# A change to a kernel

A Trainium2 kernel in raw Bass. Each change is traced through the code before it is run; then its result is given, and at the end why.

## The inputs

From the reference program:

~~~python
kernel_name = 'mk_metaformer_d2_conv_nchw512_r4_e0ccdc'
~~~

The reference program's inputs, by name, type and shape:

~~~text
x: float32 [16, 128, 24, 24]
L0_conv_codebook: float32 [1024]
L0_conv_bias: float32 [128]
L0_ffn_Wg: float32 [128, 8]
L0_ffn_W1: float32 [8, 128, 512]
L0_ffn_W2: float32 [8, 512, 128]
L1_conv_bias: float32 [128]
L1_conv_up_filter: float32 [12]
L1_conv_down_filter: float32 [12]
L1_ffn_router_w: float32 [128, 8]
L1_ffn_w1: float32 [8, 128, 256]
L1_ffn_w2: float32 [8, 256, 128]
L1_ffn_w3: float32 [8, 128, 256]
~~~

## The kernel

This version passes the check below. Parts that the changes do not touch are left out, as marked.

~~~python
from contextlib import ExitStack, contextmanager
import numpy as np
import concourse.bass as bass
from concourse import mybir
F32 = mybir.dt.float32
F32R = mybir.dt.float32r
BF16 = mybir.dt.bfloat16
I32 = mybir.dt.int32
U32 = mybir.dt.uint32
ALU = mybir.AluOpType
ACT = mybir.ActivationFunctionType
AX = mybir.AxisListType
P = 128
IMAGES, SIDE = 16, 24
PIXELS = SIDE * SIDE
TOKENS = IMAGES * PIXELS
TILES = TOKENS // P
EXPERTS = 8
FF = 512
BLOCKS = 2 * TILES + EXPERTS
TABLE = BLOCKS + 8
REGION = TOKENS + P
SPARE = TABLE - 2 * TILES
PAY = 132
DEST, WEIGHT = P, P + 1
NORM_STEPS, PICK_STEPS, PLACE_STEPS = 3, 5, 4
CGS, CIN = 5, 26
CP = CGS * SIDE
# ... lines 29 to 32 left out
NW = SIDE * IMAGES
KLEN = TAPS * CP
WRING, NRING = 4, 3
ROWS = 5
TPX = ROWS * SIDE
QT = 5
IG = 4
IMAGE_GROUPS = IMAGES // IG
GROUPS = IMAGE_GROUPS * QT
NC = IG * P
CHOICES = 2 * IG
# ... lines 44 to 47 left out
PPX = 2 * UP
N_UP = 2 * ROWS + 4
N_DOWN = 2 * ROWS
GAIN = float(np.sqrt(2.0))
# ... lines 52 to 60 left out
def pixels(q):
    return (ROWS if q < QT - 1 else SIDE - ROWS * (QT - 1)) * SIDE
# ... lines 63 to 65 left out
def need(eng, sem, value, beat=None):
    if isinstance(value, int) and value <= 0:
        return
    eng.wait_ge(sem, value)
    if beat is not None:
        eng.sem_inc(beat, 1)
# ... lines 72 to 85 left out
class Chain:
    def __init__(self, eng, sem, base=0):
        self.eng, self.sem, self.base, self.n = eng, sem, base, 0
    def after(self, ins, beat=None):
        ins.then_inc(self.sem, 1)
        self.n += 1
        need(self.eng, self.sem, self.base + self.n, beat)
def conv0_phase(nc, io, r, xs, x):
    with ExitStack() as ctx:
        sb = lambda n, s, d=F32: ctx.enter_context(nc.sbuf_tensor(n, s, d))
        sem = ctx.enter_context(stage_semaphores(nc, ""))
        cen = sb("c0_cen", [P, NW, CIN])
        part, rstd = sb("c0_part", [P, NW]), sb("c0_rstd", [P, NW])
# ... lines 99 to 106 left out
        ps = [ctx.enter_context(nc.psum_tensor(f"c0_acc{i}", [P, 512], F32)) for i in range(4)]
# ... lines 108 to 110 left out
        (cleared, ones_set, summed, mean_ready, centred, squared, var_summed, var_ready, var_eps, std_ready, inverted, rstd_ready,
         before_ready) = (sem("c0_" + n) for n in ("cleared", "ones", "summed", "mean", "centred", "squared", "var_summed", "var",
# ... lines 113 to 119 left out
        def _(sp):
# ... lines 121 to 129 left out
        def _(pool):
            nc.gpsimd.memset(sq[LAST_P:CP, :, LAST_CIN:CIN], 0.0).then_inc(cleared, 1)
            pool.wait_ge(cleared, 1)
            nc.gpsimd.memset(nrm[:, :, :, 0:HALO, :].rearrange("p s g w t -> p (s g) w t"), 0.0).then_inc(cleared, 1)
            nc.gpsimd.memset(nrm[:, :, :, HALO + SIDE:, :].rearrange("p s g w t -> p (s g) w t"), 0.0).then_inc(cleared, 1)
            nc.gpsimd.memset(r.ones[:], 1.0).then_inc(ones_set, 1)
            pool.wait_ge(cleared, 3)
            pool.wait_ge(ones_set, 1)
            pool.wait_ge(rstd_ready, 1)
            for i in range(CIN):
                if i >= NRING:
                    pool.wait_ge(split_ready, i - NRING + 1)
                nc.gpsimd.tensor_tensor(nrm[0:CP, i % NRING, :, HALO:HALO + SIDE, :].rearrange("p g w t -> p g (w t)"),
                                        cen[0:CP, :, i].rearrange("p (g n) -> p g n", g=IMAGE_GROUPS),
                                        rstd[0:CP, :].rearrange("p (g n) -> p g n", g=IMAGE_GROUPS), ALU.mult).then_inc(normed, 1)
        @block.scalar
        def _(act):
# ... lines 147 to 153 left out
            act.dma_start(r.blank[:].rearrange("p e c -> p (e c)"), io["blank"]).then_inc(route_consts, 16)
            act.dma_start(xs[EXPERTS * REGION:, :], io["blank_rows"]).then_inc(blank_in, 16)
# ... lines 156 to 160 left out
            def high_w(i):
# ... lines 162 to 164 left out
                nc.scalar.activation(wh[0:CP, i % 2], wring[0:CP, i % WRING], ACT.Copy).then_inc(wh_ready, 1)
            def high_x(i):
                act.wait_ge(normed, i + 1)
                nc.scalar.activation(ph[0:CP, i % 2], nrm[0:CP, i % NRING], ACT.Copy).then_inc(ph_ready, 1)
            def scale_out(i):
                act.wait_ge(acc_ready, i + 1)
                acc = ps[i % 4][0:CP, 0:NW].rearrange("p (a b t) -> p a b t", b=2, t=IG)
                for odd in range(2):
                    ins = nc.scalar.activation(acc[:, :, odd, :], acc[:, :, odd, :], ACT.Identity, bias=bias[0:CP, i:i + 1],
                                               scale=osign[0:CP, (i + odd) % 2:(i + odd) % 2 + 1])
                ins.then_inc(scaled, 1)
# ... lines 176 to 178 left out
            nc.scalar.activation(rstd[0:CP], rstd[0:CP], ACT.Sqrt).then_inc(std_ready, 1)
            for i in range(2):
                high_w(i)
            act.wait_ge(cleared, 3)
# ... lines 183 to 193 left out
        def _(pe):
# ... lines 195 to 199 left out
            def variance(q):
                pe.wait_ge(var_summed, q + 1)
                nc.tensor.matmul(ps_stat[q][0:CP, Q:2 * Q], mean_w[0:CP], part[0:CP, quarter(q)], start=True, stop=True
                                 ).then_inc(var_ready, 1)
# ... lines 204 to 209 left out
            for i in range(CIN):
# ... lines 211 to 215 left out
                for n in range(3 * TAPS):
                    kw, (w, v) = n // 3, parts[n % 3]
                    ins = nc.tensor.matmul(ps[i % 4][0:CP, 0:NW], w[0:CP, h, kw * CP:(kw + 1) * CP], v[0:CP, h, :, kw:kw + SIDE, :].rearrange("p g w t -> p g (w t)"),
                                           start=n == 0, stop=n == 3 * TAPS - 1)
                ins.then_inc(acc_ready, 1)
        @block.vector
        def _(dve):
            def add_up(q):
                dve.wait_ge(x_in[q], 16)
                nc.vector.tensor_reduce(part[0:CP, quarter(q)], x[0:CP, quarter(q), :], AX.X, ALU.add).then_inc(summed, 1)
# ... lines 226 to 230 left out
            def sum_squares(q):
                if q == 0:
                    dve.wait_ge(cleared, 1)
                dve.wait_ge(squared, q + 1)
                nc.vector.tensor_reduce(part[0:CP, quarter(q)], sq[0:CP, quarter(q), :], AX.X, ALU.add).then_inc(var_summed, 1)
            def add_eps(q):
                dve.wait_ge(var_ready, q + 1)
# ... lines 238 to 246 left out
            def add_out(i):
                dve.wait_ge(scaled, i + 1)
                nc.vector.tensor_tensor(x[0:CP, :, i], ps[i % 4][0:CP, 0:NW], x[0:CP, :, i], ALU.add).then_inc(acc_free, 1)
# ... lines 250 to 268 left out
            dve.wait_ge(std_ready, 1)
            nc.vector.reciprocal(rstd[0:CP], rstd[0:CP]).then_inc(inverted, 1)
            dve.wait_ge(inverted, 1)
            nc.vector.tensor_tensor(rstd[0:CP], rstd[0:CP], check[0:CP], ALU.mult).then_inc(rstd_ready, 1)
# ... lines 273 to 285 left out
class Routing:
    def __init__(self, nc, ctx):
        sb = lambda n, s, d=F32: ctx.enter_context(nc.sbuf_tensor(n, s, d))
        self.x = sb("x", [P, GROUPS, IG, P])
        self.ident = sb("ident", [P, P])
        self.before = sb("before", [P, P], BF16)
        self.ones = sb("ones", [P, P], BF16)
        self.blank = sb("blank", [P, EXPERTS, PAY])
# ... lines 294 to 300 stand in the diff
        self.gl = sb("gl", [P, N_UP * PPX], F32R)
        self.down = sb("down", [P, N_DOWN * TPX])
class ExpertWeights:
    def __init__(self, nc, ctx, layer):
        sb = lambda n, d=F32: ctx.enter_context(nc.sbuf_tensor(f"{n}_{layer}", [P, EXPERTS * FF], d))
        self.w1h, self.w1l, self.w2 = sb("w1h", F32R), sb("w1l", F32R), sb("w2")
        self.w1f = self.w1l[:].bitcast(F32)
def weights_load(wt, eng, io, layer, w_in):
    k2 = FF // P if layer == 0 else FF // P // 2
# ... lines 310 to 320 stand in the diff
def norm_measure(m, dve, ig, q, x):
    nc, px, g = m.nc, pixels(q), QT * ig + q
    ch = Chain(dve, m.chain, NORM_STEPS * g)
    for t in range(IG):
        ins = nc.vector.bn_stats(m.stats[0:px, t, :], x[:, t, :])
    ch.after(ins, m.beat)
# ... lines 327 to 348 stand in the diff
                                     ).then_inc(m.shifted, 1)
def norm_apply_by_act(m, act, ig, q, out, x):
    px = pixels(q)
    need(act, m.shifted, QT * ig + q + 1, m.act_beat)
    for t in range(IG):
        ins = m.nc.scalar.activation(out[:, t, :], x[:, t, :], ACT.Identity, bias=m.shift[0:px, t:t + 1],
                                     scale=m.rstd[0:px, t:t + 1])
    ins.then_inc(m.applied, 1)
class Router:
    def __init__(self, nc, ctx, sem, r, layer, xs, one_table=True):
# ... lines 359 to 374 stand in the diff
            self.passed = sb("passed", [1, TABLE, EXPERTS])
            self.t_e, self.t_prev, self.t_j, self.t_f = (sb(f"tab{i}", [1, TABLE]) for i in range(4))
        self.ps_t, self.ps_l, self.ps_rank = ps("t"), ps("l"), ps("rank")
        self.scattered = [sem(f"scattered{q}") for q in range(QT)]
        (self.chain, self.pool_beat, self.xn_ready, self.turned, self.xnt_ready, self.logits_ready,
         self.picked_ready, self.gap_ready, self.exp_ready, self.rank_ready, self.slot_ready, self.counted,
         self.tail_ready, self.tails, self.cleared, self.dve_beat) = (
            sem(f"route_{n}") for n in ("chain", "pool_beat", "xn", "turned", "xnt", "logits", "picked", "gap", "exp",
                             "rank", "slot", "counted", "tail", "tails", "cleared", "dve_beat"))
# ... lines 384 to 407 stand in the diff
    px = pixels(q)
    need(act, ro.norm.applied, QT * ig + q + 1)
    ro.nc.scalar.activation(ro.xn[0:px, q, 1, :, 0:P], ro.xn[0:px, q, 0, :, 0:P], ACT.Copy).then_inc(ro.xn_ready, 1)
def route_turn(ro, pe, ig, q):
    px, g = pixels(q), QT * ig + q
    need(pe, ro.norm.applied, g + 1)
    need(pe, ro.xnt_ready, g)
    for t in range(IG):
        ins = ro.nc.tensor.transpose(ro.ps_t[:, t * P:t * P + px], ro.xn[0:px, q, 0, t, 0:P], ro.r.ident[0:px, 0:px])
    ins.then_inc(ro.turned, 1)
def route_copy_turned(ro, act, ig, q):
    px, g = pixels(q), QT * ig + q
# ... lines 420 to 423 left out
def route_logits(ro, pe, ig, q):
    px, g = pixels(q), QT * ig + q
    need(pe, ro.xnt_ready, g + 1)
    need(pe, ro.picked_ready, g)
    for t in range(IG):
        ins = ro.nc.tensor.matmul(ro.ps_l[0:px, t * EXPERTS:(t + 1) * EXPERTS], ro.xnt[:, t, 0:px],
                                    ro.r.wg[:, ro.layer, :], start=True, stop=True)
    ins.then_inc(ro.logits_ready, 1)
def route_pick(ro, dve, ig, q):
    nc, px, g = ro.nc, pixels(q), QT * ig + q
    ch = Chain(dve, ro.chain, (PICK_STEPS + PLACE_STEPS) * g)
    need(dve, ro.logits_ready, g + 1, ro.dve_beat)
    cols = lambda t: ro.ps_l[0:px, t * EXPERTS:(t + 1) * EXPERTS]
    for t in range(IG):
        ins = nc.vector.max(ro.top[0:px, t, :], cols(t))
# ... lines 439 to 449 stand in the diff
def route_exponent(ro, act, ig, q):
    px, g = pixels(q), QT * ig + q
    need(act, ro.gap_ready, g + 1)
    ro.nc.scalar.activation(ro.ex[0:px], ro.gap[0:px], ACT.Exp).then_inc(ro.exp_ready, 1)
def route_ranks(ro, pe, ig, q, tb=None):
    nc, px, g = ro.nc, pixels(q), QT * ig + q
    need(pe, ro.picked_ready, g + 1)
    if tb is not None and isinstance(ig, int) and (ig, q) == FIRST_REST:
        nc.tensor.matmul(ro.ps_rank[:, IG * EXPERTS:(IG + 1) * EXPERTS], ro.r.ones[:], ro.earlier[:], start=True, stop=True
                         ).then_inc(tb.part_counted, 1)
    out = lambda t: ro.ps_rank[0:px, t * EXPERTS:IG * EXPERTS]
    nc.tensor.matmul(out(0), ro.r.before[0:px, 0:px], ro.picked[0:px].rearrange("p t e -> p (t e)"), start=True, stop=False)
# ... lines 462 to 466 left out
def route_place(ro, dve, ig, q):
    nc, px, g = ro.nc, pixels(q), QT * ig + q
    ch = Chain(dve, ro.chain, (PICK_STEPS + PLACE_STEPS) * g + PICK_STEPS)
# ... lines 470 to 476 left out
    rank = ro.rank[0:px].rearrange("p (t e) -> p t e", e=EXPERTS).unsqueeze(2).to_broadcast([px, IG, 2, EXPERTS])
# ... lines 478 to 483 left out
def route_scatter(ro, pool, ig, q):
    px, g = pixels(q), QT * ig + q
    need(pool, ro.xn_ready, g + 1, ro.pool_beat)
    need(pool, ro.slot_ready, g + 1, ro.pool_beat)
    for t in range(IG):
        for k in range(2):
            c = 2 * t + k
            ro.nc.gpsimd.indirect_dma_start(ro.xs, bass.IndirectOffsetOnAxis(ap=ro.slot[0:px, q, c:c + 1], axis=0),
                                              ro.xn[0:px, q, k, t, :], None).then_inc(ro.scattered[q], 16)
def route_count_all(ro, pe):
    pe.wait_ge(ro.chain, (PICK_STEPS + PLACE_STEPS) * GROUPS)
    ro.nc.tensor.matmul(ro.ps_rank[:, 0:EXPERTS], ro.r.ones[:], ro.earlier[:], start=True, stop=True
                          ).then_inc(ro.counted, 1)
def route_make_table(ro, dve):
    nc, r = ro.nc, ro.r
    ch = Chain(dve, ro.chain, (PICK_STEPS + PLACE_STEPS) * GROUPS)
    dve.wait_ge(ro.counted, 1)
    ch.after(nc.vector.tensor_copy(ro.count[:], ro.ps_rank[:, 0:EXPERTS]))
    nc.vector.tensor_tensor(ro.tail_i[:], ro.count[0:1], r.region[0:1, 0:EXPERTS], ALU.add).then_inc(ro.tail_ready, 1)
# ... lines 503 to 528 left out
class Tables:
# ... lines 530 to 533 left out
    def __init__(self, nc, ctx, sem, ro, r, room):
        sb = lambda n, s, d=F32: ctx.enter_context(nc.sbuf_tensor(f"tables_{n}", s, d))
        self.nc, self.ro, self.r = nc, ro, r
        n, m = self.PART, self.TABLE_END
        self.part = (sb("wide", [1, n, EXPERTS], BF16), *(sb(k, [1, n])[:] for k in ("expert", "pack", "past", "past_e")))
        cut = lambda at, size: room[:, at:at + size]
        self.rest = (cut(0, m * EXPERTS).rearrange("p (t e) -> p t e", e=EXPERTS),
                     *(cut(m * (EXPERTS + k), m) for k in range(4)))
        self.below, self.sums = sb("below", [1, EXPERTS, EXPERTS]), sb("sums", [1, EXPERTS, EXPERTS])
        self.n_i, self.n, self.upto = sb("n_i", [1, EXPERTS], I32), sb("n", [1, EXPERTS]), sb("upto", [1, EXPERTS])
        self.done = sb("done", [1, EXPERTS + 1])
        self.chain, self.part_ready, self.rest_ready, self.part_counted = (
            sem("table_" + k) for k in ("chain", "part", "rest", "part_counted"))
        self.steps = 0
def tables_chain(tb, dve):
    ch = Chain(dve, tb.chain, tb.steps)
# ... lines 550 to 560 left out
def tables_passed(tb, dve, ch, scratch, size, at):
    wide, expert, _, _, past_e = scratch
# ... lines 563 to 566 left out
def tables_rows(tb, dve, ch, scratch, size, first, n, begin, ready):
    nc, (wide, _, _, past, past_e) = tb.nc, scratch
# ... lines 569 to 575 left out
    nc.vector.tensor_scalar(tb.r.table[:, 0, first:first + size], past[:, 0:size], float(P), None, ALU.mult).then_inc(ready, 1)
def tables_pack(tb, dve, ch, scratch, size, first, ready):
    nc, (_, expert, pack, _, _) = tb.nc, scratch
# ... lines 579 to 584 left out
    nc.vector.tensor_copy(tb.r.table[:, 1, first:first + n], pack[:, 0:n]).then_inc(ready, 1)
def tables_part(tb, dve, step):
    nc, ro, ch = tb.nc, tb.ro, tables_chain(tb, dve)
# ... lines 588 to 605 left out
def tables_rest(tb, dve, step):
    nc, ro, r, ch = tb.nc, tb.ro, tb.r, tables_chain(tb, dve)
    if step == 0:
        need(dve, ro.counted, 1)
        ch.after(nc.vector.tensor_copy(ro.count[0:1], ro.ps_rank[0:1, 0:EXPERTS]))
        nc.vector.tensor_tensor(ro.tail_i[:], ro.count[0:1], r.region[0:1, 0:EXPERTS], ALU.add).then_inc(ro.tail_ready, 1)
# ... lines 612 to 626 left out
def route_store_tail(ro, sp, e):
# ... lines 628 to 630 left out
    sp.dma_start(ro.xs[bass.ds(end, P), :], ro.r.blank[:, e, :]).then_inc(ro.tails, 16)
def route_finish(ro, pool):
    for q in range(QT):
        pool.wait_ge(ro.scattered[q], 16 * CHOICES * IMAGE_GROUPS)
def route0_phase(nc, io, r, wt, xs, c0_x, x1d):
    with ExitStack() as ctx:
        sem = ctx.enter_context(stage_semaphores(nc, "r0_"))
        ro = Router(nc, ctx, sem, r, 0, xs)
# ... lines 639 to 649 left out
        def _(sp):
            store_x(sp, 0)
            def load(ig, q):
                if q == 0:
                    sp.wait_ge(x_out[ig], 16)
                if ig:
                    sp.wait_ge(ro.norm.applied, QT * (ig - 1) + q + 1)
# ... lines 657 to 674 left out
        @block.scalar
        def _(act):
            act.wait_ge(x_out[0], 16)
            for ig in range(1, IMAGE_GROUPS):
                store_x(act, ig)
# ... lines 680 to 687 stand in the diff
            route_exponent(ro, act, *LAST)
            act.wait_ge(w_in, 32)
            nc.scalar.activation(wt.w1h[:], wt.w1f, ACT.Copy).then_inc(w_split, 1)
            act.wait_ge(g_ready, 1)
            nc.scalar.activation(r.gh[:], fa[:], ACT.Copy).then_inc(gh_ready, 1)
        @block.gpsimd
        def _(pool):
# ... lines 695 to 698 left out
        def _(pe):
# ... lines 700 to 709 left out
        def _(dve):
            def step(ig, q):
                last = before(ig, q)
                need(dve, x_in[q], 16 * CGS * (ig + 1), ro.norm.beat)
                norm_measure(ro.norm, dve, ig, q, r.x[0:pixels(q), bass.ds(QT * ig + q, 1)].rearrange("p a t c -> p (a t) c"))
# ... lines 715 to 721 stand in the diff
            route_pick(ro, dve, *LAST)
            dve.wait_ge(factors_in, 64)
            nc.vector.scalar_tensor_tensor(fa[:], fa[:], 4.0, fb[:], ALU.mult, ALU.mult).then_inc(g_ready, 1)
            route_place(ro, dve, *LAST)
            route_make_table(ro, dve)
            nc.vector.tensor_tensor(r.down[:], r.down[:], down_b[:], ALU.mult)
            dve.wait_ge(gh_ready, 1)
            nc.vector.tensor_tensor(r.gl[:], fa[:], r.gh[:].bitcast(F32), ALU.subtract)
            dve.wait_ge(w_split, 1)
            nc.vector.tensor_tensor(wt.w1l[:], wt.w1f, wt.w1h[:].bitcast(F32), ALU.subtract)
class Experts:
    U, AHEAD = 8, 7
    STEPS = BLOCKS // U
    def __init__(self, nc, sem, r, wt, layer, xs, ys, sbuf, psum, turn_b=None):
        self.nc, self.r, self.wt, self.layer, self.xs, self.ys, self.turn_b = nc, r, wt, layer, xs, ys, turn_b
        self.chunks = FF // P if layer == 0 else FF // P // 2
        self.hid = self.chunks * P
        self.xg, self.dest, self.weight, self.xh, self.xl, self.gate, self.h, self.ht, self.y = sbuf
        self.ps_x, self.ps_h, self.ps_ht, self.ps_y = psum
        self.x_in = [sem(f"x_in{s}") for s in range(self.U)]
        self.stored = [sem(f"stored{s}") for s in range(self.U)]
        (self.x_turned, self.x_split, self.h_ready, self.gated, self.hid_ready, self.h_turned, self.ht_ready, self.y_done,
         self.y_ready, self.hi_done, self.pool_beat) = (
            sem(n) for n in ("x_turned", "x_split", "h_ready", "gated", "hid_ready", "h_turned", "ht_ready", "y_done",
                             "y_ready", "hi_done", "pool_beat"))
# ... lines 747 to 763 left out
def experts_load(ex, sp, second_part=None, besides=None):
    U, AHEAD = ex.U, ex.AHEAD
    row = lambda b: sp.value_load(ex.r.table[0:1, 0, bass.ds(b, 1)], min_val=0, max_val=EXPERTS * REGION + (SPARE - 1) * P)
    def load(b, slot, again):
# ... lines 768 to 770 left out
        sp.dma_start(ex.xg[:, slot, :], ex.xs[bass.ds(start, P), :]).then_inc(ex.x_in[slot], 16)
# ... lines 772 to 781 left out
def experts_scatter(ex, pool):
    U = ex.U
# ... lines 784 to 786 left out
        ex.nc.gpsimd.indirect_dma_start(ex.ys, bass.IndirectOffsetOnAxis(ap=ex.dest[:, s:s + 1], axis=0),
                                        ex.y[:, s, :], None).then_inc(ex.stored[s], 16)
# ... lines 789 to 791 left out
def experts_multiply(ex, pe, second_part=None, room=None, before_steps=None):
# ... lines 793 to 799 left out
    def turn_x(b, s, turn_no, early):
# ... lines 801 to 805 left out
        nc.tensor.transpose(ex.ps_x[s % 2][:, 0:P], ex.xg[:, s % U, 0:P], r.ident[:]).then_inc(x_turned, 1)
# ... lines 807 to 817 left out
    def turn_h(b, s, early):
# ... lines 819 to 823 left out
        for c in range(chunks):
            ins = nc.tensor.transpose(ex.ps_ht[s % 2][:, c * P:(c + 1) * P], ex.h[:, s % 2, c * P:(c + 1) * P], r.ident[:])
        ins.then_inc(h_turned, 1)
    def second_product(b, s, w, early):
# ... lines 828 to 832 left out
        for c in range(chunks):
            ins = nc.tensor.matmul(ex.ps_y[s % 2][:, 0:P], ex.ht[:, s % 2, c * P:(c + 1) * P],
                                   wt.w2[:, bass.ds(w + c * P, P)], start=c == 0, stop=c == chunks - 1)
        ins.then_inc(y_done, 1)
# ... lines 837 to 872 left out
def experts_activate(ex, act):
    nc, U, layer = ex.nc, ex.U, ex.layer
# ... lines 875 to 885 left out
    def answer(b, s):
        act.wait_ge(ex.y_done, b + 1)
        nc.scalar.activation(ex.y[:, s % U, :], ex.ps_y[s % 2][:, 0:P], ACT.Copy,
                             scale=ex.weight[:, s % U:s % U + 1]).then_inc(ex.y_ready, 1)
    activate(0, 0, True)
    activate(1, 1, True)
    def step(it, s, first):
        b = U * it + s
        if not (first and s == 0):
# ... lines 895 to 898 left out
def experts_split(ex, dve, besides=None):
    nc, U, layer, hid = ex.nc, ex.U, ex.layer, ex.hid
    def split(b, s, turn_no, early):
        dve.wait_ge(ex.x_turned, b + 1)
        if not early:
            dve.wait_ge(ex.h_ready, b - 1)
# ... lines 905 to 911 stand in the diff
        nc.vector.tensor_tensor(ex.xl[:, i, :], ex.ps_x[i][:, 0:P], ex.xh[:, i, :].bitcast(F32), ALU.subtract
                                ).then_inc(ex.x_split, 1)
    def gate_product(b, s, early):
        dve.wait_ge(ex.gated, b + 1)
# ... lines 916 to 918 left out
        nc.vector.tensor_tensor(ex.h[:, i, :], ex.gate[:, i, :], ex.ps_h[i][:, hid:2 * hid], ALU.mult
# ... lines 920 to 923 left out
    if layer:
# ... lines 925 to 939 left out
def expert0_phase(nc, r, wt, xs, ys):
    with ExitStack() as ctx:
        sb = lambda n, s, d=F32: ctx.enter_context(nc.sbuf_tensor(f"e0_{n}", s, d))
        sem = ctx.enter_context(stage_semaphores(nc, "e0_"))
        ps = lambda n: [ctx.enter_context(nc.psum_tensor(f"e0_ps_{n}{i}", [P, 512], F32)) for i in range(2)]
        U = Experts.U
        sbuf = (sb("xg", [P, U, PAY]), sb("dest", [P, U], I32), sb("weight", [P, U]), sb("xh", [P, 2, P], F32R),
                sb("xl", [P, 2, P], F32R), None, sb("h", [P, 2, FF]), sb("ht", [P, 2, FF]), sb("y", [P, U, P]))
        ex = Experts(nc, sem, r, wt, 0, xs, ys, sbuf, (ps("x"), ps("h"), ps("ht"), ps("y")))
        block = ctx.enter_context(nc.Block())
        @block.sync
        def _(sp):
            experts_load(ex, sp)
        @block.gpsimd
        def _(pool):
            experts_scatter(ex, pool)
        @block.tensor
        def _(pe):
            experts_multiply(ex, pe)
        @block.scalar
        def _(act):
            experts_activate(ex, act)
        @block.vector
        def _(dve):
            experts_split(ex, dve)
class Answers:
    def __init__(self, nc, ctx, sem, r, ys, ring):
        self.nc, self.r, self.ring = nc, r, ring
        self.places = ys[0:ANSWERS].rearrange("(g p n) c -> p g (n c)", p=TPX, n=CHOICES)
        self.y = ctx.enter_context(nc.sbuf_tensor(f"answers_{ring}", [P, ring, IG, 2, P], F32))
        self.y_in = [sem(f"y_in{i}") for i in range(ring)]
        self.half, self.added, self.beat = sem("half"), sem("added"), sem("add_beat")
def answers_load(an, sp, ig, q):
    px, s = pixels(q), q % an.ring
    need(sp, an.added, QT * ig + last_user(q, an.ring, QT) + 1)
    sp.dma_start(an.y[0:px, s].rearrange("p t k c -> p (t k c)"),
                 an.places[0:px, bass.ds(QT * ig + q, 1), :].rearrange("p a n -> p (a n)")).then_inc(an.y_in[s], 16)
def answers_add(an, eng, vector, ig, q):
    px, s, g = pixels(q), q % an.ring, QT * ig + q
    per_turn = len(range(s, QT, an.ring))
    x = an.r.x[0:px, bass.ds(g, 1)].rearrange("p a t c -> p (a t) c")
    need(eng, an.y_in[s], 16 * (per_turn * ig + q // an.ring + 1), an.beat)
    vector.tensor_tensor(x, x, an.y[0:px, s, :, 0, :], ALU.add).then_inc(an.half, 1)
    need(eng, an.half, g + 1, an.beat)
    vector.tensor_tensor(x, x, an.y[0:px, s, :, 1, :], ALU.add).then_inc(an.added, 1)
def conv1_expert1_phase(nc, io, r, wt, xs, ys):
    with ExitStack() as ctx:
# ... lines 987 to 993 stand in the diff
        xf = sb("xf", [P, 2, NC])
        xh, xl = sb("xh", [P, QT, NC], F32R), sb("xl", [P, QT, NC], F32R)
        a, c = sb("a", [P, ARING, 2, NC]), sb("c", [P, R, NC])
        ro = Router(nc, ctx, sem, r, 1, xs, one_table=False)
        tb = Tables(nc, ctx, sem, ro, r, a[0:1].rearrange("p b t n -> p (b t n)"))
        ps_y = [ctx.enter_context(nc.psum_tensor(f"c1_py{i}", [P, 512], F32)) for i in range(2)]
        ps_z = [ctx.enter_context(nc.psum_tensor(f"c1_pz{i}", [P, 512], F32)) for i in range(3)]
        (xf_clear, bias_in, bias_high, bias_split, xh_ready, xl_ready, y_raw, y_copied, y_leaky, y_clip, down_done,
         z_added, w_in, w_high, w_low) = (
            sem(n) for n in ("xf_clear", "bias_in", "bias_high", "bias_split", "xh", "xl", "y_raw", "y_copied", "y_leaky", "y_clip",
                             "down_done", "z_added", "w_in", "w_high", "w_low"))
# ... lines 1005 to 1010 left out
        after = lambda n: [s + n for s in DOWN]
        U = Experts.U
        hid = FF // 2
        room = c[:].rearrange("p r n -> p (r n)")
# ... lines 1015 to 1022 left out
        ex = Experts(nc, sem, r, wt, 1, xs, ys, sbuf, ([ps_z[2], ro.ps_t], ps_y, ps_z[0:2], [ro.ps_l, ro.ps_rank]),
# ... lines 1024 to 1045 left out
        def _(sp):
            sp.wait_ge(xf_clear, 1)
            for i in range(2):
                sp.dma_start(xf[TPX:TPX + 1, i], io["bias1"]).then_inc(bias_in, 16)
# ... lines 1050 to 1058 left out
            for q in range(QT):
                sp.wait_ge(ro.scattered[q], 16 * CHOICES * (FIRST_REST[0] + (1 if q < FIRST_REST[1] else 0)))
# ... lines 1061 to 1064 left out
            def second_part():
                sp.wait_ge(tb.rest_ready, 2)
                sp.wait_ge(ro.tails, 16 * EXPERTS)
                for q in range(QT):
                    sp.wait_ge(ro.scattered[q], 16 * CHOICES * ALL)
            experts_load(ex, sp, second_part, tails)
        @block.gpsimd
        def _(pool):
            nc.gpsimd.memset(xf[:], 0.0).then_inc(xf_clear, 1)
            def add(ig, q):
# ... lines 1075 to 1090 left out
        def _(pe):
            def three(out, wcols, k, mv_h, mv_l, start, stop):
                for n, (w, v) in enumerate(((r.gl, mv_h), (r.gh, mv_l), (r.gh, mv_h))):
                    ins = nc.tensor.matmul(out, w[0:k, wcols], v, start=start and n == 0, stop=stop and n == 2)
                return ins
            def up(ig, p):
# ... lines 1097 to 1105 left out
                for j, (m, k, q) in enumerate(parts):
                    ins = three(ps_y[p % 2][0:PPX, :], up_w(m), k, xh[0:k, q, :], xl[0:k, q, :], j == 0, j == len(parts) - 1)
                ins.then_inc(y_raw, 1)
            def down(ig, p):
                need(pe, y_clip, BATCHES * ig + p // 2 + 1)
                t, rho = divmod(p, ROWS)
                for q, m in ((t - 1, ROWS + rho), (t, rho)):
# ... lines 1113 to 1117 left out
                    ins = nc.tensor.matmul(ps_z[q % 3][0:rows, :], r.down[0:PPX, m * TPX:m * TPX + rows], c[0:PPX, p % R, :],
                                           start=p == ROWS * q, stop=p == last_pair(q))
                ins.then_inc(down_done, 1)
# ... lines 1121 to 1133 left out
            def room(what, s):
# ... lines 1135 to 1146 left out
            experts_multiply(ex, pe, lambda: pe.wait_ge(tb.rest_ready, 2), room, lambda: route_count_all(ro, pe))
        @block.scalar
        def _(act):
            act.wait_ge(bias_in, 32)
            for q in range(QT):
                ins = nc.scalar.activation(xh[:, q], xf[:, 0], ACT.Copy)
            ins.then_inc(bias_high, 1)
# ... lines 1154 to 1160 left out
            def high_x(ig, q):
# ... lines 1162 to 1164 left out
                nc.scalar.activation(xh[0:px, q], xf[0:px, q % 2], ACT.Copy).then_inc(xh_ready, 1)
            def copy_y(ig, p):
                need(act, y_raw, PAIRS * ig + p + 1)
                need(act, y_leaky, BATCHES * ig + last_user(p // 2, ARING, BATCHES) + 1)
                nc.scalar.activation(a[0:PPX, p // 2 % ARING, p % 2, :], ps_y[p % 2][0:PPX, :], ACT.Copy).then_inc(y_copied, 1)
            def step(it, n):
# ... lines 1171 to 1174 left out
                for ig, q in due(it, n, ROOT):
                    norm_root(lnc, act, ig, q)
                for ig, q in due(it, n, after(2)):
                    norm_root(ro.norm, act, ig, q)
                for ig, q in due(it, n, after(4)):
                    route_copy_rows(ro, act, ig, q)
                for ig, q in due(it, n, after(5)):
                    route_copy_turned(ro, act, ig, q)
# ... lines 1183 to 1189 stand in the diff
                if e is not None:
                    act.wait_ge(w_in, 32)
                    nc.scalar.activation(wt.w1h[:, e * FF:(e + 1) * FF], wt.w1f[:, e * FF:(e + 1) * FF], ACT.Copy).then_inc(w_high, 1)
            turns(act, step)
            act.wait_ge(down_done, PAIRS * ALL)
            experts_activate(ex, act)
        @block.vector
        def _(dve):
            tables_prepare(tb, dve)
            dve.wait_ge(bias_high, 1)
            for q in range(QT):
                ins = nc.vector.tensor_tensor(xl[:, q], xf[:, 0], xh[:, q].bitcast(F32), ALU.subtract)
            ins.then_inc(bias_split, 1)
# ... lines 1203 to 1211 left out
            def leaky(ig, b):
                i, clamp, ps = BATCHES * ig + b, 256.0 / GAIN, batch_of(b)
# ... lines 1214 to 1217 left out
                nc.vector.scalar_tensor_tensor(out, raw, 0.2, raw, ALU.mult, ALU.max).then_inc(y_leaky, 1)
                need(dve, y_leaky, i + 1)
                nc.vector.tensor_scalar(out, out, clamp, -clamp, ALU.min, ALU.max).then_inc(y_clip, 1)
            def sum_z(ig, q):
                px, g = pixels(q), QT * ig + q
                need(dve, down_done, PAIRS * ig + last_pair(q) + 1)
                x = r.x[0:px, bass.ds(g, 1)].rearrange("p a t c -> p (a t c)")
                nc.vector.scalar_tensor_tensor(x, ps_z[q % 3][0:px, :], GAIN, x, ALU.mult, ALU.add).then_inc(z_added, 1)
                need(dve, z_added, g + 1, ro.norm.beat)
                norm_measure(ro.norm, dve, ig, q, r.x[0:px, bass.ds(g, 1)].rearrange("p a t c -> p (a t) c"))
            def step(it, n):
                for ig, p in pair(it, n):
                    if p == batch_of(p // 2)[-1]:
                        leaky(ig, p // 2)
                for ig, q in due(it, n, SCALE):
                    norm_scale(lnc, dve, ig, q)
                    norm_shift(lnc, dve, ig, q)
# ... lines 1235 to 1241 stand in the diff
                    measure(ig, q)
                for ig, q in due(it, n, after(1)):
                    sum_z(ig, q)
                for ig, q in due(it, n, after(7)):
# ... lines 1246 to 1249 left out
                if e is not None:
                    dve.wait_ge(w_high, e + 1)
                    cols = slice(e * FF, (e + 1) * FF)
                    nc.vector.tensor_tensor(wt.w1l[:, cols], wt.w1f[:, cols], wt.w1h[:, cols].bitcast(F32), ALU.subtract).then_inc(w_low, 1)
                if table_at(it, n) is not None:
# ... lines 1255 to 1259 left out
def combine_phase(nc, r, ys, out):
    with ExitStack() as ctx:
        sem = ctx.enter_context(stage_semaphores(nc, "m_"))
# ... lines 1263 to 1266 left out
        def _(sp):
            groups(sp, lambda ig, q: answers_load(an, sp, ig, q))
        @block.vector
        def _(dve):
            groups(dve, lambda ig, q: answers_add(an, dve, nc.vector, ig, q))
        @block.scalar
        def _(act):
# ... lines 1274 to 1278 left out
            act.wait_ge(stored, 16 * GROUPS)
def host_layouts(a):
    f32 = np.float32
    x = np.asarray(a["x"])
    io = {}
# ... lines 1284 to 1303 left out
    col = np.arange(NW) // IG % SIDE
    io["check"] = (1.0 - 2.0 * ((row[:, None] + col) % 2)).astype(f32)
    sgn = 1.0 - 2.0 * (row % 2)
    io["osign"] = np.stack([-sgn, sgn], 1).astype(f32)
# ... lines 1308 to 1310 left out
    io["w2_0"] = np.asarray(a["L0_ffn_W2"]).reshape(EXPERTS, 4, P, P).transpose(2, 0, 1, 3)
    io["w1_1"] = np.concatenate([np.asarray(a["L1_ffn_w1"]), np.asarray(a["L1_ffn_w3"])], 2).transpose(1, 0, 2)
    io["w2_1"] = np.asarray(a["L1_ffn_w2"]).reshape(EXPERTS, 2, P, P).transpose(2, 0, 1, 3)
    p = np.arange(P)
    io["ident"] = np.eye(P, dtype=f32)
    io["before"] = (p[:, None] < p[None, :]).astype(f32)
# ... lines 1317 to 1327 stand in the diff
    pix = (np.arange(P) < TPX)[:, None]
    fa, fb = np.zeros((P, N_UP, PPX), f32), np.zeros((P, N_UP, PPX), f32)
    mats = [(s, r, s == 1) for s in range(2) for r in range(ROWS)] + [(0, r, True) for r in range(4)]
    for m, (s, r, with_bias) in enumerate(mats):
        d = (ROWS if s == 0 else 0) + r - h[:, None]
# ... lines 1333 to 1335 left out
        if with_bias:
            fa[TPX, m], fb[TPX, m] = 1.0, 0.25
    io["up_a"], io["up_b"] = fa, fb
    e, j = np.arange(P) // UP, np.arange(P) % UP
# ... lines 1340 to 1370 left out
    io = {k[3:]: nc.dram_tensor(k, v.shape, mybir.dt.from_np(v.dtype), kind="ExternalInput").ap() for k, v in arrays.items()}
# ... lines 1372 to 1375 left out
~~~

## The check

Each version is built for the chip and then run in the instruction-level simulator with its race detector on. The run must end, and the outputs must be finite and agree with the reference within bounds. A version can fail by a data race, a semaphore race, a deadlock, NaN or inf, wrong values, a read of memory that it has not written, or a refusal by the build. The simulator fills memory that was never written with NaN and refuses most reads of bytes that still belong to an earlier tile.

## Change 1, to the kernel above

~~~diff
--- before.py
+++ after.py
@@ -294,7 +294,7 @@
         self.iota8 = sb("iota8", [P, CHOICES, EXPERTS])
         self.region = sb("region", [P, IG * EXPERTS])
         self.block_no = sb("block_no", [1, TABLE])
-        self.dest = sb("dest", [P, GROUPS, CHOICES], I32)
+        self.dest = sb("dest", [P, GROUPS, CHOICES])
         self.wg = sb("wg", [P, 2, EXPERTS])
         self.table = sb("table", [1, 2, TABLE], I32)
         self.gh = sb("gh", [P, N_UP * PPX], F32R)
@@ -310,11 +310,25 @@
     eng.dma_start(wt.w1f, io[f"w1_{layer}"].rearrange("p e f -> p (e f)")).then_inc(w_in, 16)
     eng.dma_start(wt.w2[:].rearrange("p (e k) -> p e k", e=EXPERTS)[:, :, 0:k2 * P],
                   io[f"w2_{layer}"].rearrange("p e c d -> p e (c d)")).then_inc(w_in, 16)
+class Small:
+    def __init__(self, nc, ctx, name, in_psum):
+        self.nc, self.ctx, self.name, self.in_psum = nc, ctx, name, in_psum
+    def of(self, user):
+        name = f"{self.name}_{user}"
+        room = self.ctx.enter_context(self.nc.psum_tensor(name, [P, 512], F32) if self.in_psum
+                                      else self.nc.sbuf_tensor(name, [P, 256], F32))
+        at = [0]
+        def cut(cols):
+            at[0] += cols
+            return room[:, at[0] - cols:at[0]]
+        return cut
 class Norm:
-    def __init__(self, nc, ctx, sem, name, eps):
+    def __init__(self, nc, ctx, sem, name, eps, small):
+        small = small.of("norm")
         sb = lambda n, s: ctx.enter_context(nc.sbuf_tensor(f"{name}_{n}", s, F32))
         self.nc, self.eps = nc, eps
-        self.stats, self.mv = sb("stats", [P, IG, 6]), sb("mv", [P, IG, 2])
+        self.stats = sb("stats", [P, IG, 6])
+        self.mv, self.std = small(IG * 2).rearrange("p (t s) -> p t s", s=2), small(IG)
         self.rstd, self.shift = sb("rstd", [P, IG]), sb("shift", [P, IG])
         self.chain, self.beat = sem(f"{name}_chain"), sem(f"{name}_beat")
         self.var_ready, self.std_ready, self.shifted, self.act_beat, self.applied = (sem(f"{name}_{n}") for n in ("var", "std", "shift", "act_beat", "applied"))
@@ -327,22 +341,16 @@
     for t in range(IG):
         ins = nc.vector.bn_aggr(m.mv[0:px, t, :], m.stats[0:px, t, :])
     ch.after(ins)
-    nc.vector.tensor_scalar(m.rstd[0:px], m.mv[0:px, :, 1], m.eps, None, ALU.add).then_inc(m.var_ready, 1)
+    nc.vector.tensor_scalar(m.std[0:px], m.mv[0:px, :, 1], m.eps, None, ALU.add).then_inc(m.var_ready, 1)
 def norm_root(m, act, ig, q):
     px = pixels(q)
     need(act, m.var_ready, QT * ig + q + 1)
-    m.nc.scalar.activation(m.rstd[0:px], m.rstd[0:px], ACT.Sqrt).then_inc(m.std_ready, 1)
+    m.nc.scalar.activation(m.std[0:px], m.std[0:px], ACT.Sqrt).then_inc(m.std_ready, 1)
 def norm_scale(m, dve, ig, q):
     nc, px, g = m.nc, pixels(q), QT * ig + q
     ch = Chain(dve, m.chain, NORM_STEPS * g + 2)
     need(dve, m.std_ready, g + 1)
-    ch.after(nc.vector.reciprocal(m.rstd[0:px], m.rstd[0:px]))
-def norm_apply(m, dve, ig, q, out, x):
-    px = pixels(q)
-    for t in range(IG):
-        ins = m.nc.vector.tensor_scalar(out[:, t, :], x[:, t, :], m.mv[0:px, t, 0:1], m.rstd[0:px, t:t + 1],
-                                           ALU.subtract, ALU.mult)
-    ins.then_inc(m.applied, 1)
+    ch.after(nc.vector.reciprocal(m.rstd[0:px], m.std[0:px]))
 def norm_shift(m, dve, ig, q):
     px = pixels(q)
     m.nc.vector.scalar_tensor_tensor(m.shift[0:px], m.mv[0:px, :, 0], -1.0, m.rstd[0:px], ALU.mult, ALU.mult
@@ -359,16 +367,19 @@
         sb = lambda n, s, d=F32: ctx.enter_context(nc.sbuf_tensor(f"r{layer}_{n}", s, d))
         ps = lambda n: ctx.enter_context(nc.psum_tensor(f"r{layer}_ps_{n}", [P, 512], F32))
         self.nc, self.r, self.layer, self.xs = nc, r, layer, xs
-        self.norm = Norm(nc, ctx, sem, f"ln{layer}", 1e-5)
+        small = Small(nc, ctx, f"r{layer}_small", one_table)
+        self.norm = Norm(nc, ctx, sem, f"ln{layer}", 1e-5, small)
+        own, weight = small.of("dve"), small.of("weight")
         self.xn = sb("xn", [P, QT, 2, IG, PAY])
         self.xnt = sb("xnt", [P, IG, P])
-        self.top, self.top_at = sb("top", [P, IG, 8]), sb("top_at", [P, IG, 8], U32)
-        self.gap, self.ex, self.den = sb("gap", [P, IG]), sb("ex", [P, IG]), sb("den", [P, IG])
-        self.onehot, self.picked = sb("onehot", [P, IG, 2, EXPERTS]), sb("picked", [P, IG, EXPERTS], BF16)
-        self.earlier = sb("earlier", [P, EXPERTS], BF16)
-        self.group_sum = sb("group_sum", [P, EXPERTS])
-        self.rank, self.prod = sb("rank", [P, IG * EXPERTS]), sb("prod", [P, IG, 2, EXPERTS])
-        self.slot_f, self.slot = sb("slot_f", [P, CHOICES]), sb("slot", [P, QT, CHOICES], I32)
+        eights = lambda: own(IG * 8).rearrange("p (t e) -> p t e", e=8)
+        pairs = lambda: own(CHOICES * EXPERTS).rearrange("p (t k e) -> p t k e", k=2, e=EXPERTS)
+        self.top, self.top_at = sb("top", [P, IG, 8]), eights().bitcast(U32)
+        self.gap, self.ex, self.den = weight(IG), weight(IG), weight(IG)
+        self.onehot, self.prod = sb("onehot", [P, IG, 2, EXPERTS]), pairs()
+        self.picked, self.earlier = sb("picked", [P, IG, EXPERTS], BF16), sb("earlier", [P, EXPERTS], BF16)
+        self.group_sum, self.rank, self.slot_f = own(EXPERTS), own(IG * EXPERTS), own(CHOICES)
+        self.slot = sb("slot", [P, QT, CHOICES], I32)
         self.count, self.tail_i = sb("count", [P, EXPERTS]), sb("tail_i", [1, EXPERTS], I32)
         if one_table:
             self.nblk_i, self.nblk, self.upto = sb("nblk_i", [P, EXPERTS], I32), sb("nblk", [P, EXPERTS]), sb("upto", [P, EXPERTS])
@@ -384,24 +395,16 @@
 def route_clear(ro, pool):
     ro.nc.gpsimd.memset(ro.xn[:], 0.0).then_inc(ro.cleared, 1)
     ro.nc.gpsimd.memset(ro.earlier[:], 0.0).then_inc(ro.cleared, 1)
-def route_dest(ro, dve, ig, q):
-    px = pixels(q)
-    if isinstance(ig, int) and ig == 0 and q == 0:
-        dve.wait_ge(ro.cleared, 2)
-    need(dve, ro.scattered[q], 16 * CHOICES * ig)
-    ro.nc.vector.tensor_copy(
-        ro.xn[0:px, q, :, :, DEST].bitcast(I32),
-        ro.r.dest[0:px, bass.ds(QT * ig + q, 1), :].rearrange("p a (t k) -> p k (a t)", k=2))
-def route_normalise(ro, dve, ig, q):
-    px = pixels(q)
-    route_dest(ro, dve, ig, q)
-    norm_apply(ro.norm, dve, ig, q, ro.xn[0:px, q, 0, :, 0:P],
-                    ro.r.x[0:px, bass.ds(QT * ig + q, 1)].rearrange("p a t c -> p (a t) c"))
-def route_normalise_by_act(ro, act, ig, q):
+def route_dest(ro, act, ig, q):
     px = pixels(q)
     if isinstance(ig, int) and ig == 0 and q == 0:
         act.wait_ge(ro.cleared, 2)
     need(act, ro.scattered[q], 16 * CHOICES * ig)
+    ro.nc.scalar.activation(
+        ro.xn[0:px, q, :, :, DEST],
+        ro.r.dest[0:px, bass.ds(QT * ig + q, 1), :].rearrange("p a (t k) -> p k (a t)", k=2), ACT.Copy)
+def route_normalise(ro, act, ig, q):
+    px = pixels(q)
     norm_apply_by_act(ro.norm, act, ig, q, ro.xn[0:px, q, 0, :, 0:P],
                       ro.r.x[0:px, bass.ds(QT * ig + q, 1)].rearrange("p a t c -> p (a t) c"))
 def route_copy_rows(ro, act, ig, q):
@@ -439,11 +442,15 @@
     ch.after(ins, ro.dve_beat)
     for t in range(IG):
         ins = nc.vector.max_index(ro.top_at[0:px, t, :], ro.top[0:px, t, :], cols(t))
-    nc.vector.tensor_tensor(ro.gap[0:px], ro.top[0:px, :, 1], ro.top[0:px, :, 0], ALU.subtract).then_inc(ro.gap_ready, 1)
+    for t in range(IG):
+        less = nc.vector.tensor_scalar(ro.gap[0:px, t:t + 1], ro.top[0:px, t, 1:2], ro.top[0:px, t, 0:1], None, ALU.subtract)
+    less.then_inc(ro.gap_ready, 1)
     ch.after(ins)
     ch.after(nc.vector.tensor_tensor(ro.onehot[0:px], ro.r.iota8[0:px].rearrange("p (t k) e -> p t k e", k=2),
                                      ro.top_at[0:px, :, 0:2].unsqueeze(3).to_broadcast([px, IG, 2, EXPERTS]), ALU.is_equal))
-    ch.after(nc.vector.tensor_tensor(ro.picked[0:px], ro.onehot[0:px, :, 0, :], ro.onehot[0:px, :, 1, :], ALU.add))
+    with nc.allow_low_precision(reason="a sum of two flags is 0 or 1"):
+        flags = nc.vector.tensor_reduce(ro.picked[0:px], ro.onehot[0:px].rearrange("p t k e -> p t e k"), AX.X, ALU.add)
+    ch.after(flags)
     dve.sem_inc(ro.picked_ready, 1)
     nc.vector.tensor_reduce(ro.group_sum[0:px], ro.picked[0:px].rearrange("p t e -> p e t"), AX.X, ALU.add
                             ).then_inc(ro.chain, 1)
@@ -680,8 +687,10 @@
             def step(ig, q):
                 last = before(ig, q)
                 norm_root(ro.norm, act, ig, q)
+                route_dest(ro, act, ig, q)
                 if last:
                     route_exponent(ro, act, *last)
+                route_normalise(ro, act, ig, q)
                 route_copy_rows(ro, act, ig, q)
                 route_copy_turned(ro, act, ig, q)
             groups(act, step)
@@ -715,7 +724,7 @@
                 if last:
                     route_pick(ro, dve, *last)
                 norm_scale(ro.norm, dve, ig, q)
-                route_normalise(ro, dve, ig, q)
+                norm_shift(ro.norm, dve, ig, q)
                 if last:
                     route_place(ro, dve, *last)
             groups(dve, step)
@@ -905,7 +914,7 @@
         i, slot = s % 2, s % U
         if not isinstance(turn_no, int) or turn_no:
             dve.wait_ge(ex.stored[slot], 16 * turn_no)
-        nc.vector.tensor_copy(ex.dest[:, slot:slot + 1], ex.xg[:, slot, DEST:DEST + 1].bitcast(I32))
+        nc.vector.tensor_copy(ex.dest[:, slot:slot + 1], ex.xg[:, slot, DEST:DEST + 1])
         nc.vector.tensor_copy(ex.weight[:, slot:slot + 1], ex.xg[:, slot, WEIGHT:WEIGHT + 1])
         nc.vector.tensor_copy(ex.xh[:, i, :], ex.ps_x[i][:, 0:P]).then_inc(ex.hi_done, 1)
         dve.wait_ge(ex.hi_done, b + 1)
@@ -987,7 +996,7 @@
         sb = lambda n, s, d=F32: ctx.enter_context(nc.sbuf_tensor(f"c1_{n}", s, d))
         sem = ctx.enter_context(stage_semaphores(nc, "c1_"))
         an = Answers(nc, ctx, sem, r, ys, 2)
-        lnc = Norm(nc, ctx, sem, "lnc", 1e-6)
+        lnc = Norm(nc, ctx, sem, "lnc", 1e-6, Small(nc, ctx, "lnc_small", False))
         R, ARING = 10, 3
         BATCHES = (PAIRS + 1) // 2
         batch_of = lambda b: range(2 * b, min(2 * b + 2, PAIRS))
@@ -1183,7 +1192,8 @@
                 for ig, q in due(it, n, SCALE):
                     normalise(ig, q)
                 for ig, q in due(it, n, after(3)):
-                    route_normalise_by_act(ro, act, ig, q)
+                    route_dest(ro, act, ig, q)
+                    route_normalise(ro, act, ig, q)
                 for ig, q in due(it, n, after(8)):
                     route_exponent(ro, act, ig, q)
                 e = split_at(it, n)
@@ -1235,7 +1245,6 @@
                 for ig, q in due(it, n, after(3)):
                     norm_scale(ro.norm, dve, ig, q)
                     norm_shift(ro.norm, dve, ig, q)
-                    route_dest(ro, dve, ig, q)
                 for ig, q in due(it, n, SPLIT):
                     low_x(ig, q)
                 for ig, q in due(it, n, MEASURE):
@@ -1317,11 +1326,11 @@
     io["iota8"] = np.broadcast_to(np.arange(EXPERTS, dtype=f32), (P, IG, 2, EXPERTS)).reshape(P, CHOICES * EXPERTS)
     io["region"] = np.broadcast_to(np.arange(EXPERTS, dtype=f32) * REGION, (P, IG, EXPERTS)).reshape(P, IG * EXPERTS)
     io["block_no"] = np.arange(TABLE, dtype=f32).reshape(1, TABLE)
-    io["dest"] = (np.arange(GROUPS)[:, None] * TPX * CHOICES + p[:, None, None] * CHOICES + np.arange(CHOICES)).astype(np.int32)
-    blank = np.zeros((EXPERTS + SPARE, P, PAY), np.int32)
+    io["dest"] = (np.arange(GROUPS)[:, None] * TPX * CHOICES + p[:, None, None] * CHOICES + np.arange(CHOICES)).astype(f32)
+    blank = np.zeros((EXPERTS + SPARE, P, PAY), f32)
     blank[:, :, DEST] = ANSWERS + np.arange((EXPERTS + SPARE) * P).reshape(EXPERTS + SPARE, P)
-    io["blank"] = blank[:EXPERTS].transpose(1, 0, 2).reshape(P, EXPERTS * PAY).view(np.float32)
-    io["blank_rows"] = blank[EXPERTS:].reshape(SPARE * P, PAY).view(np.float32)
+    io["blank"] = blank[:EXPERTS].transpose(1, 0, 2).reshape(P, EXPERTS * PAY)
+    io["blank_rows"] = blank[EXPERTS:].reshape(SPARE * P, PAY)
     fu, fd = np.asarray(a["L1_conv_up_filter"]), np.asarray(a["L1_conv_down_filter"])
     h, w = np.arange(P) // SIDE, np.arange(P) % SIDE
     e, j = np.arange(PPX) // UP, np.arange(PPX) % UP
~~~

### Trace

1. The hunks, in order.
- `Routing.dest`: I32 to F32.
- New `Small`: each `of(user)` opens one room, a [P, 512] F32 PSUM tensor or a [P, 256] SBUF tensor, cut by columns.
- `Norm`: `mv` and a new `std` come from the room; `stats`, `rstd`, `shift` stay in SBUF.
- `norm_measure`, `norm_root`, `norm_scale` pass through `std`; `norm_apply` goes.
- `Router`: rooms `norm`, `dve`, `weight`, in PSUM when `one_table` holds (layer 0), in SBUF for layer 1.
- `route_dest` moves from VectorE to ScalarE with its waits on `cleared` and `scattered[q]`; `route_normalise` is the ScalarE form without those waits.
- `route_pick`: `gap` by four `tensor_scalar`, `picked` by a `tensor_reduce`.
- Phase 0 steps: ScalarE gains `route_dest` and `route_normalise`; VectorE runs `norm_shift`.
- `experts_split`: the `dest` copy loses its bitcast.
- `lnc` gets an SBUF room; the layer 1 steps follow the move.
- Host `dest` and `blank` become f32.

2. Space. Layer 0 holds `ps_t`, `ps_l`, `ps_rank` plus three rooms of 512 × 4 = 2048 bytes: 6 printed banks of 8. Columns cut: norm 8 + 4 = 12; dve 32 + 64 + 8 + 32 + 8 = 144; weight 12. All fit 512 and 256. Layer 1 adds four SBUF rooms of 1 KiB and drops about 0.6 KiB. The phase total cannot be formed, since the lines that set `UP` and `Tables.PART` are left out.

3. Legality of the PSUM operands. The Trainium skill page "PSUM — Partial Sum Buffer" states that VectorE and ScalarE writes to PSUM need 4-byte dtypes and that a VectorE instruction takes at most one tensor input from PSUM. `top_at` is U32 and the rest F32; the BF16 `picked` and `earlier` stay in SBUF. `max_index` reads `top` (SBUF) and `ps_l`: one. The `is_equal` reads `iota8` (SBUF) and `top_at`: one. `norm_shift` reads `mv` (PSUM) and `rstd` (SBUF): one. `reciprocal` reads `std` alone. `slot`, the scatter's index, stays in SBUF. The body of `route_place` is mostly left out (470 to 483); `onehot` in SBUF against `rank` in PSUM is the only pairing suggested by the printed line.

4. The values of `dest`. The largest is 19 × 960 + 127 × 8 + 7 = 19263, and blank rows add at most (8 + 16) × 128 = 3072 to `ANSWERS`. All are far below 2^24, so the ScalarE copy and the F32 to I32 copy in `split` are exact. `route_dest` writes both k at column 128; `route_copy_rows` copies `0:P` only and leaves it alone.

5. Do two engines meet in the norm bank in phase 0? VectorE order for group g: measure(g), pick(g−1), scale(g), shift(g), place(g−1). ScalarE touches the bank only in `norm_root`. For g = 0: `bn_aggr` is waited on by `ch.after`, the add raises `var_ready` to 1, the Sqrt waits for 1 and raises `std_ready` to 1, `norm_scale` waits for 1. `route_pick` between them names no norm buffer. Root(7) waits `var_ready` ≥ 8, raised by measure(7), the last VectorE access before it; root(19) waits 20. The bank alternates cleanly.

6. Does the weight bank alternate? Pick(g−1) writes `gap` and `less.then_inc(ro.gap_ready, 1)`; `route_exponent` waits for g and raises `exp_ready`. The remaining pick lines use `top_at`, `onehot`, `picked`, `group_sum`, none in that room. The wait on `exp_ready` and the `den` lines in `route_place` are left out. The first three `less` instructions carry no increment; the same page gives the VectorE queue as strict FIFO and says attached increments fire on completion, and the last one carries it.

7. `rstd` and `shift` are single buffers, now read by ScalarE in phase 0. Can scale(g+1) overwrite `rstd` under apply(g)? Scale(g+1) waits `std_ready` ≥ g+2, raised by root(g+1). ScalarE runs apply(g), then `route_copy_rows` with `need(act, ro.norm.applied, QT * ig + q + 1)`, then root(g+1). For g = 0 the wait for `applied` ≥ 1 precedes root(1); for g = 18 the wait for 19 precedes root(19). That wait orders it. Does measure(g+1) overwrite `mv` under shift(g)? `shifted` is waited on by ScalarE only. Place(g−1) lies between with chain waits on later VectorE instructions for g ≥ 1. For g = 0 `last` is empty, and `bn_aggr` of group 1 follows `ch.after(ins, m.beat)` on its `bn_stats`, issued after shift(0). The completion of a later instruction on the FIFO engine is waited on before the write.

8. Deadlock in phase 0? ScalarE step g: root(g) needs measure(g). `route_dest` needs `scattered[q]` ≥ 128·ig, the scatter of group g−5, which needs `xn_ready` and `slot_ready` ≥ g−4, both raised by step g−4. Exponent(g−1) needs pick(g−1), which needs logits(g−1) and so `route_copy_turned` of step g−1. Apply(g) needs shift(g), after root(g). Place(g−1) needs exponent(g−1), already issued. For g = 5 the wait is `scattered[0]` ≥ 128, eight DMAs of 16. Every wait points backwards. The `load` wait on `applied` still counts one per group.

9. Is the `DEST` write complete before the scatter reads `xn[0:px, q, k, t, :]`? The `route_dest` activation has no increment. The scatter waits `xn_ready` ≥ g+1, raised by `route_copy_rows`, which itself waits on `applied`, raised by a ScalarE instruction issued after the `DEST` copy. So a later instruction of the same FIFO queue has completed first. In layer 1 dest and normalise are adjacent at `after(3)` and copy rows follows at `after(4)` with the same wait.

10. The waits removed from VectorE: `cleared` ≥ 2 and `scattered[q]`. VectorE still updates `earlier` and writes `slot[q]` and the weight column in place(g). Place(g) follows pick(g), which waits `logits_ready` ≥ g+1 ← `xnt_ready` ← `turned` ← `applied` ≥ g+1 ← ScalarE, which passed both waits in `route_dest` before apply(g). The order survives through four semaphores, in both layers.

11. The new `route_pick` lines. The `less` instructions read `top` after `ch.after` on `max`. `ch.after(ins)` still names the last `max_index`, and the number of chain increments stays 4 + 1 = `PICK_STEPS`. The BF16 reduce output stands inside `allow_low_precision`, and its values are 0 or 1. `std` is written over `0:px` before each read, 120 rows or 96 for q = 4.

12. Weighing. No printed line yields a certain fault. The riskiest new access is VectorE's overwrite of `rstd` and `shift` while ScalarE applies the previous group, closed by `need(act, ro.norm.applied, QT * ig + q + 1)` ahead of the next root. Remaining risk sits in unprinted parts: operand pairs of `route_place` in PSUM, the layer 1 SBUF total, and timing in the weight bank. The forecast is a pass.

Verdict before the run: it passes the check (chance of passing: 66 in 100).

### Result

The version passed the check. It also gave the right result on a Trainium2 chip.

## Why change 1 passed

A near version failed with a data race:

~~~text
PsumBankConflict: PSUM bank conflict (core 0): PE WRITE(r0_ps_l) and the earlier DVE WRITE(r0_ps_l) both use PSUM bank 1, partitions 0-31, and nothing orders them: the earlier instruction is DVE instruction #117 and engine PE is only synchronized with DVE instructions through #108.
Prior Instruction I-2388 : DVE TensorScalarPtr wait:S[r0_ln0_chain]>=5 out=[dt.float32@r0_ps_l_set+136:[[512, 120], [1, 4]]] in=[dt.float32@r0_ps_l_set+129:[[512, 120], [2, 4]], 0.00001] op0=AluOpType.add reverse0=False op1=AluOpType.bypass reverse1=False apply_transpose=False is_tensor_scalar_addr=False is_scalar_tensor_tensor=False is_tensor_tensor_scan=False negate_second_output=False  update:S[r0_ln0_var]++1
[cut]
~~~

From that version to this one (the hunks that bear on the fault; 3 others are left out):

~~~diff
--- before.py
+++ after.py
@@ -312,11 +312,18 @@
                   io[f"w2_{layer}"].rearrange("p e c d -> p e (c d)")).then_inc(w_in, 16)
 class Small:
-    def __init__(self, bank, first):
-        self.bank, self.at = bank, first
-    def __call__(self, cols):
-        self.at += cols
-        return self.bank[:, self.at - cols:self.at]
+    def __init__(self, nc, ctx, name, in_psum):
+        self.nc, self.ctx, self.name, self.in_psum = nc, ctx, name, in_psum
+    def of(self, user):
+        name = f"{self.name}_{user}"
+        room = self.ctx.enter_context(self.nc.psum_tensor(name, [P, 512], F32) if self.in_psum
+                                      else self.nc.sbuf_tensor(name, [P, 256], F32))
+        at = [0]
+        def cut(cols):
+            at[0] += cols
+            return room[:, at[0] - cols:at[0]]
+        return cut
 class Norm:
     def __init__(self, nc, ctx, sem, name, eps, small):
+        small = small.of("norm")
         sb = lambda n, s: ctx.enter_context(nc.sbuf_tensor(f"{name}_{n}", s, F32))
         self.nc, self.eps = nc, eps
@@ -361,16 +368,16 @@
         ps = lambda n: ctx.enter_context(nc.psum_tensor(f"r{layer}_ps_{n}", [P, 512], F32))
         self.nc, self.r, self.layer, self.xs = nc, r, layer, xs
-        self.ps_t, self.ps_l, self.ps_rank = ps("t"), ps("l"), ps("rank")
-        small = Small(self.ps_l, P)
+        small = Small(nc, ctx, f"r{layer}_small", one_table)
         self.norm = Norm(nc, ctx, sem, f"ln{layer}", 1e-5, small)
+        own, weight = small.of("dve"), small.of("weight")
         self.xn = sb("xn", [P, QT, 2, IG, PAY])
         self.xnt = sb("xnt", [P, IG, P])
-        eights = lambda: small(IG * 8).rearrange("p (t e) -> p t e", e=8)
-        pairs = lambda: small(CHOICES * EXPERTS).rearrange("p (t k e) -> p t k e", k=2, e=EXPERTS)
+        eights = lambda: own(IG * 8).rearrange("p (t e) -> p t e", e=8)
+        pairs = lambda: own(CHOICES * EXPERTS).rearrange("p (t k e) -> p t k e", k=2, e=EXPERTS)
         self.top, self.top_at = sb("top", [P, IG, 8]), eights().bitcast(U32)
-        self.gap, self.ex, self.den = small(IG), small(IG), small(IG)
+        self.gap, self.ex, self.den = weight(IG), weight(IG), weight(IG)
         self.onehot, self.prod = sb("onehot", [P, IG, 2, EXPERTS]), pairs()
         self.picked, self.earlier = sb("picked", [P, IG, EXPERTS], BF16), sb("earlier", [P, EXPERTS], BF16)
-        self.group_sum, self.rank, self.slot_f = small(EXPERTS), small(IG * EXPERTS), small(CHOICES)
+        self.group_sum, self.rank, self.slot_f = own(EXPERTS), own(IG * EXPERTS), own(CHOICES)
         self.slot = sb("slot", [P, QT, CHOICES], I32)
         self.count, self.tail_i = sb("count", [P, EXPERTS]), sb("tail_i", [1, EXPERTS], I32)
~~~

The weakest place was the move of the small buffers into PSUM for layer 0. The Trainium skill page "PSUM — Partial Sum Buffer" states the rule: two engines on one bank and 32-partition quadrant at once collide, even at disjoint columns.

The near version cut the buffers from the logits bank with `small = Small(self.ps_l, P)`: `mv` took columns 128 to 135 and `std` began at 136. The message matches: the VectorE `tensor_scalar` that adds eps writes `r0_ps_l_set+136`, reads `+129` with step 2 and raises `r0_ln0_var` (I-2388, DVE instruction #117). The only printed TensorE write into `ps_l` in layer 0 is the `route_logits` matmul. For group 0 that function waits on `xnt_ready` alone, since `need` emits no wait for `picked_ready` ≥ 0, and by the message that covers VectorE only through #108.

Here `small.of("norm")`, `small.of("dve")` and `small.of("weight")` each open a `[P, 512]` F32 `psum_tensor`, 2048 bytes per partition, one bank. No printed TensorE instruction writes these rooms, and in layer 0 `ps_l` keeps the logits alone. In the norm room the printed accesses alternate: the Sqrt waits on `var_ready`, and `norm_scale` waits on `std_ready` before the reciprocal, the shift and the next `bn_aggr`. Before the change these buffers sat in SBUF. `lnc` and layer 1 use SBUF rooms.

The trace in hindsight. Step 5 decided it, with the six separate banks counted in step 2: the norm room alternates through `var_ready` and `std_ready`. The trace never stated that TensorE stays out of the rooms, which is what the near version broke. The SBUF dropped in step 2 counts to 172 columns, 688 bytes, nearer 0.7 KiB than 0.6. Steps 3, 6 and 10 rested on left-out lines of `route_place` (operand pairs, the wait on `exp_ready`, the writes to `earlier` and `slot`); steps 8 and 10 on the left-out waits of `route_copy_turned`; step 4 on the unprinted `ANSWERS`. The result settles the three doubts of step 12: the operand pairs gave right values, the build accepted the layer 1 space, and the detector reported no conflict in the weight room. The chip run separately gave correct values.

To carry over. When small scratch buffers move into PSUM, list every engine that touches the bank, not only the columns, and find the semaphore that orders each pair. Spare columns of a bank that a matmul writes are usable only if that matmul is ordered against every other engine's access to the same bank and quadrant.
